# A change to a kernel

A Trainium2 kernel in raw Bass. Each change is traced through the code before it is run; then its result is given, and at the end why.

## The inputs

From the reference program:

~~~python
kernel_name = 'mk_macaron_d1_jaxref_r8_ea4a94'
~~~

The reference program's inputs, by name, type and shape:

~~~text
L0_attn_x: float32 [4, 1024, 128]
L0_attn_w_down_q: float32 [64, 128]
L0_attn_w_down_kv: float32 [64, 128]
L0_attn_w_up_q: float32 [1024, 64]
L0_attn_w_up_k: float32 [1024, 64]
L0_attn_w_up_v: float32 [1024, 64]
L0_attn_w_out: float32 [128, 1024]
L0_attn_ln_scale: float32 [128]
L0_attn_ln_bias: float32 [128]
L0_ffn_Wg: float32 [8, 128, 128]
L0_ffn_Wu: float32 [8, 128, 128]
L0_ffn_Wd: float32 [8, 128, 128]
L0_ffn_Wr: float32 [128, 8]
L0_ffn_temperature: float32 [1]
~~~

## The kernel

This version passes the check below. Parts that the changes do not touch are left out, as marked.

~~~python
from contextlib import ExitStack
import numpy as np
import concourse.bass as bass
from concourse import mybir
F32 = mybir.dt.float32
F16 = mybir.dt.float16
ALU = mybir.AluOpType
ACT = mybir.ActivationFunctionType
AX = mybir.AxisListType
B, S, D = 4, 1024, 128
H, DH = 16, 64
E, I = 8, 128
P = 128
T = B * S
NT = T // P
NQ = T // 512
TB = S // P
PAIRS = H // 2
UNITS = B * PAIRS
GROUPS = UNITS // 2
HALF = H * DH // 2
EPS = 1e-5
ZONE_LOW = float(0.5 - np.log(4.0 / 3.0))
CENTER = float(1.0 / np.e)
Z_LOW = float(np.log(ZONE_LOW / (1.0 - ZONE_LOW)))
MAX_SCALE = 64.0
def rope_tables():
    inv_freq = 1.0 / 10000.0 ** (np.arange(0, DH, 2, dtype=np.float32) / DH)
    freqs = np.outer(np.arange(S, dtype=np.float32), inv_freq)
    cos = np.concatenate([np.cos(freqs), np.cos(freqs)], -1)[:, ::2]
    sin = np.concatenate([np.sin(freqs), np.sin(freqs)], -1)[:, ::2]
    return np.stack([np.tile(cos.T[:DH // 2], (4, 1)), np.tile(sin.T[:DH // 2], (4, 1))], 1).astype(np.float32)
def up_columns(wq, wk):
    four = np.stack([np.transpose(w)[:, i::2] for w in (wq, wk) for i in range(2)], 1)
    return np.concatenate([four, four], 0)
def build(nc, x, wg, wu, wd, wr, temp, wdq, wdkv, wup_in, wuv, wo, lns, lnb, rope, out):
    with ExitStack() as ctx:
        def sb(name, shape, dt=F32):
            return ctx.enter_context(nc.sbuf_tensor(name, shape, dt))
        def sem(name):
            return ctx.enter_context(nc.semaphore(name))
        ps = ctx.enter_context(nc.psum_tensor("ps", [P, 8, 512], F32))
        xg = sb("xg", [P, B + 2, TB, D])
        xs = xg[:, 1:B + 1].rearrange("p b t d -> p (b t) d")
        ident = sb("ident", [P, P])
        ident16 = sb("ident16", [P, P], F16)
        xt_hi = sb("xt_hi", [P, T], F16)
        xt_lo = sb("xt_lo", [P, T], F16)
        w_ffn = {n: (sb(n + "_hi", [P, E, P], F16), sb(n + "_lo", [P, E, P], F16)) for n in ("wg", "wu")}
        wd32 = sb("wd32", [P, E, P])
        wd_hi, wd_lo = sb("wd_hi", [P, E, P], F16), sb("wd_lo", [P, E, P], F16)
        wr_hi, wr_lo = sb("wr_hi", [P, E], F16), sb("wr_lo", [P, E], F16)
        rtemp = sb("rtemp", [P, 1])
        rev = sb("rev", [P, E])
        GT = (B + 2) * TB
        stat6 = sb("stat6", [P, GT, 6])
        m_dif = sb("mean_dif", [P, GT])
        tanh_bias = sb("tanh_bias", [P, 2])
        rstd, nmr, rstd2, rr, nmrr, rstd_1 = (
            sb(n, [P, GT]) for n in ("rstd", "minus_mean_rstd", "rstd2", "rstd_both", "minus_mean_both", "rstd_plus_1"))
        in_sbuf = sb("chain_temporaries", [P, 8, GT])
        in_psum = ps[:, 4, 0:8 * GT].rearrange("p (c n) -> p c n", c=8)
        cq_t, ckv_t = xt_hi, xt_lo
        CV = 2 * DH + 1
        cv_all = sb("cv_all", [P, NT, CV], F16)
        wc_hi = sb("wc_hi", [P, PAIRS, D], F16)
        wc_lo = sb("wc_lo", [P, PAIRS, D], F16)
        wup = sb("wup", [P, 4, 2, HALF], F16)
        wdn = sb("w_down_twice", [P, 2, 2, DH])
        lnsb = sb("lnsb", [P, 2])
        cs = sb("cs", [P, 2, S])
        big = 30 * 1024 - 800
        area = sb("area", [P, big])
        area_at = [0]
        def carve(n, dt=F32):
            words = n if dt is F32 else n // 2
            a = area[:, area_at[0]:area_at[0] + words]
            area_at[0] += words
            assert area_at[0] <= big, area_at
            return a if dt is F32 else a.bitcast(dt)
        FFN_WORDS, RING = 9 * 1024, 4
        area_at[0] = FFN_WORDS
        st = {n: carve(E * P) for n in ("wg", "wu")}
        st_up = carve(4 * HALF).rearrange("p (w n) -> p w n", w=4)
        st_v = carve(PAIRS * DH)
        st_o = carve(PAIRS * D)
        st_r = carve(E)
        staging_end = area_at[0]
        s_x = [sem(f"x_loaded_{n}") for n in range(B)]
        s_w = [sem(n + "_loaded") for n in ("wr", "wg", "wu", "wd")]
# ... lines 91 to 101 left out
            def load_x(c):
                sp.dma_start(xs[:, 8 * c:8 * c + 8, :], x_v[:, 8 * c:8 * c + 8, :]).then_inc(s_x[c], 16)
# ... lines 104 to 113 left out
        def load_scalar(act):
            act.dma_start(rtemp[:, 0:1], temp.rearrange("(p a) -> p a", a=1).broadcast_to([P, 1])).then_inc(s_small, 16)
            for r in range(2):
                act.dma_start(wdn[:, 0, r, :], wdq).then_inc(s_small, 16)
                act.dma_start(wdn[:, 1, r, :], wdkv).then_inc(s_small, 16)
            act.dma_start(lnsb[:, 0:1], lns.rearrange("(p a) -> p a", a=1)).then_inc(s_small, 16)
            act.dma_start(lnsb[:, 1:2], lnb.rearrange("(p a) -> p a", a=1)).then_inc(s_small, 16)
            act.dma_start(st_v.rearrange("p (j r) -> p j r", j=PAIRS), wuv.rearrange("(j p) r -> p j r", p=P)).then_inc(s_small, 16)
            act.dma_start(st_o.rearrange("p (j d) -> p j d", j=PAIRS), wo.rearrange("(j p) d -> p j d", p=P)).then_inc(s_small, 16)
        def high_half(act, n):
            src, hi, _ = split[n]
            act.wait_ge(s_w[n], 16)
            nc.scalar.copy(hi, src).then_inc(s_hi, 1)
        def low_halves(pool):
            for n, (src, hi, lo) in enumerate(split):
                pool.wait_ge(s_w[n], 16)
                pool.wait_ge(s_hi, n + 1)
                nc.gpsimd.tensor_tensor(lo, src, hi, ALU.subtract).then_inc(s_lo, 1)
        def identities(pool):
            nc.gpsimd.memset(ident[:], 0.0).then_inc(s_idz, 1)
            nc.gpsimd.memset(ident16[:], 0.0).then_inc(s_idz, 1)
            pool.wait_ge(s_idz, 2)
            for m in (ident, ident16):
                nc.gpsimd.affine_select(out=m[:], in_=m[:], compare_op=ALU.not_equal, fill=1.0, base=0,
                                        pattern=[[-1, P]], channel_multiplier=1).then_inc(s_id, 1)
            pool.wait_ge(s_id, 2)
            nc.gpsimd.memset(cv_all[:, :, DH:DH + 1], 1.0).then_inc(s_c0, 1)
        def constants(v):
            nc.vector.memset(tanh_bias[:, 0:1], (0.5 - CENTER) * 0.5 / 0.1).then_inc(s_c0, 1)
            nc.vector.memset(tanh_bias[:, 1:2], (0.5 - CENTER) * 0.5 / 0.3).then_inc(s_c0, 1)
            for e in range(E):
                nc.vector.memset(rev[:, e:e + 1], float(E - e)).then_inc(s_c0, 1)
            nc.vector.memset(xg[:, 0], 0.0).then_inc(s_c0, 1)
            nc.vector.memset(xg[:, B + 1], 0.0).then_inc(s_c0, 1)
            nc.vector.memset(mm[:], 0.0).then_inc(s_mmz, 1)
        def latent_out_product(pe):
            for g in range(2):
                for hh in range(2):
                    rows = slice(64 * hh, 64 * hh + 64)
                    for j in range(4 * g, 4 * g + 4):
                        last = nc.tensor.matmul(ps[rows, 6 + g, D * (j % 4):D * (j % 4) + D], st_v[rows, DH * j:DH * j + DH],
                                                st_o[rows, D * j:D * j + D], start=True, stop=True)
                last.then_inc(s_wc, 1)
        def latent_out_high(act, g):
            act.wait_ge(s_wc, g + 1)
            nc.scalar.copy(wc_hi[:, 4 * g:4 * g + 4, :], ps[:, 6 + g, :].rearrange("p (j d) -> p j d", d=D)).then_inc(s_wch, 1)
        def latent_out_low(v, g):
            v.wait_ge(s_wch, g + 1)
            nc.vector.tensor_tensor(wc_lo[:, 4 * g:4 * g + 4, :], ps[:, 6 + g, :].rearrange("p (j d) -> p j d", d=D),
                                    wc_hi[:, 4 * g:4 * g + 4, :], ALU.subtract).then_inc(s_wcr, 1)
        def up_high(act, w):
            act.wait_ge(s_up, 16)
            nc.scalar.copy(wup[:, w, 0, :], st_up[:, w, :]).then_inc(s_uph, 1)
        def down_high(act, n):
            act.wait_ge(s_w[3], 16)
            nc.scalar.copy(wd_hi[:, 4 * n:4 * n + 4, :], wd32[:, 4 * n:4 * n + 4, :]).then_inc(s_wdh, 1)
        def down_low(pool, n):
            pool.wait_ge(s_wdh, n + 1)
            part = slice(4 * n, 4 * n + 4)
            nc.gpsimd.tensor_tensor(wd_lo[:, part, :], wd32[:, part, :], wd_hi[:, part, :], ALU.subtract).then_inc(s_wdl, 1)
        def up_low(pool, n):
            pool.wait_ge(s_uph, n + 1)
            nc.gpsimd.tensor_tensor(wup[:, n, 1, :], st_up[:, n, :], wup[:, n, 0, :], ALU.subtract).then_inc(s_upl, 1)
        def inverse_root(link, v_eps, minus_half, root, tmp, result):
            i32 = mybir.dt.int32
            link(lambda: nc.vector.tensor_scalar(root.bitcast(i32), v_eps.bitcast(i32), -0.5, float(0x5F3759DF), ALU.mult, ALU.add))
            link(lambda: nc.vector.tensor_scalar(minus_half, v_eps, -0.5, None, ALU.mult), 2)
            for n in range(3):
                link(lambda: nc.vector.tensor_tensor(tmp, minus_half, root, ALU.mult))
                link(lambda: nc.vector.tensor_tensor(tmp, tmp, root, ALU.mult))
                link(lambda n=n: nc.vector.scalar_tensor_tensor(result if n == 2 else root, tmp, 1.5, root, ALU.add, ALU.mult))
        def chain(v, s, base):
            at = [0]
            def link(make, back=1):
                done = base + (at[0] + 1 - back)
                if done > 0:
                    v.wait_ge(s, done)
                make().then_inc(s, 1)
                at[0] += 1
            return link, at
        def norm(v, g, groups, s_chain, base, s_done, home, twice=False):
            link, at = chain(v, s_chain, base)
            at_g = slice(g * TB, (g + groups) * TB)
            rt, nm, rt2, both, nmb, plus1, md = (t[:, at_g] for t in (rstd, nmr, rstd2, rr, nmrr, rstd_1, m_dif))
            ms, vs, md_, m_, var_, v_e, m_h, tm = (home[:, c, at_g] for c in range(8))
            m_e = stat6[:, at_g, 1]
            def stats(n):
                xj = xg[:, g + n // TB, n % TB, :]
                at[0] += 1
                nc.vector.bn_stats(stat6[:, g * TB + n, :], xj).then_inc(s_chain, 1)
            made = []
            def do(make, back=1):
                made.append(lambda: link(make, back))
            do(lambda: nc.vector.tensor_reduce(ms, stat6[:, at_g, 1:5:3], AX.X, ALU.add))
            do(lambda: nc.vector.tensor_reduce(vs, stat6[:, at_g, 2:6:3], AX.X, ALU.add), 2)
            do(lambda: nc.vector.scalar_tensor_tensor(md, m_e, 2.0, ms, ALU.mult, ALU.subtract), 2)
            do(lambda: nc.vector.scalar_tensor_tensor(md_, m_e, 2.0, ms, ALU.mult, ALU.subtract), 3)
            do(lambda: nc.vector.tensor_scalar(m_, ms, 0.5, None, ALU.mult), 4)
            do(lambda: nc.vector.scalar_tensor_tensor(md, md_, 0.25, md, ALU.mult, ALU.mult), 2)
            do(lambda: nc.vector.scalar_tensor_tensor(var_, vs, 1.0 / D, md, ALU.mult, ALU.add))
            do(lambda: nc.vector.tensor_scalar(v_e, var_, EPS, None, ALU.add))
            inverse_root(do, v_e, m_h, rt, tm, rt)
            if twice:
                do(lambda: nc.vector.tensor_tensor(v_e, var_, rt, ALU.mult))
                do(lambda: nc.vector.tensor_tensor(v_e, v_e, rt, ALU.mult))
                do(lambda: nc.vector.tensor_scalar(v_e, v_e, EPS, None, ALU.add))
                inverse_root(do, v_e, m_h, rt2, tm, var_)
                do(lambda: nc.vector.tensor_tensor(both, var_, rt, ALU.mult))
                do(lambda: nc.vector.scalar_tensor_tensor(nmb, m_, -1.0, both, ALU.mult, ALU.mult))
            count = TB * groups + len(made)
            def last():
                assert at[0] == count, at
                v.wait_ge(s_chain, base + count)
                if twice:
                    nc.vector.tensor_scalar(plus1, rt, 1.0, None, ALU.add)
                nc.vector.scalar_tensor_tensor(nm, m_, -1.0, rt, ALU.mult, ALU.mult).then_inc(s_done, 1)
            return [lambda n=n: stats(n) for n in range(TB * groups)] + made + [last], base + count
        area_at[0] = 0
        qk = {n: carve(4 * S, F16).rearrange("p (u h n) -> p u h n", u=2, h=2) for n in ("Q1", "K1")}
# ... lines 233 to 237 left out
        def clear(v, n):
            if n > 8:
                v.wait_ge(s_qz, 8)
                nc.vector.memset(qk["K2"][64:65, (n - 9) // 2, (n - 9) % 2, :], -MAX_SCALE).then_inc(s_qz, 1)
                return
            if n < 8:
                t_ = qk[("Q2", "K2")[n // 4]][:, (n // 2) % 2, n % 2, :]
            else:
                t_ = cx
            nc.vector.memset(t_, 0.0).then_inc(s_qz, 1)
# ... lines 248 to 262 left out
        rsum = carve(4)
        mm = sb("max_columns", [P, 2, P])
        s_mf, s_mr = sem("misc_filled"), sem("misc_read")
        s_rc, s_rh, s_rl = sem("rotated_sum"), sem("rotated_hi"), sem("rotated_lo")
# ... lines 267 to 272 left out
        def ffn(name, at):
# ... lines 274 to 284 left out
            def temporaries(p):
                bank, small = (6, ps[:, 7, 256:256 + 3 * TB]) if p == 0 and not first else (5, ps[:, 4, 8 * GT:8 * GT + 3 * TB])
                parts = ps[:, bank, :].rearrange("p (c n) -> p c n", n=TB * E)
                return (parts[:, 0:2, :], parts[:, 2:4, :], *(parts[:, c, :].rearrange("p (t e) -> p t e", e=E) for c in range(4, 8)),
                        *(small[:, TB * c:TB * c + TB] for c in range(3)))
# ... lines 290 to 302 left out
            w_out = nc.dram_tensor(name + "_w_rows_in_dram", (B, E, S), F32).ap()
# ... lines 304 to 309 left out
            def low_by_pool(i):
                return i % 16 in (6, 8, 10) and i < 16 * B - 1
            def low_ready(i):
                mine = sum(low_by_pool(n) for n in range(i + 1))
                return (s_hlp, mine) if low_by_pool(i) else (s_hl, i + 1 - mine)
            s_y = sem(name + "_y_added")
            (g_hi, g_lo), (u_hi, u_lo) = (w_ffn[n] for n in ("wg", "wu"))
            ROUTE_LINKS, WC_AT = 25, 14
# ... lines 318 to 320 left out
            def transposed(p, a):
                return 6 if first and p == 0 and a == 1 else 5 if not first and p > 0 else 7
            def turns(body):
                for t in range(B):
                    body(t, t == B - 1)
            def sync(sp):
                o_v = out.rearrange("(n p) d -> p n d", p=P)
                def weights_to_all(i, t, k):
                    if k == 0:
                        sp.wait_ge(s_wo, 16 * (t + 1))
                    if i < by_product:
                        return
                    if i >= RING:
                        sp.wait_ge(s_gw, i - (RING - 1))
                    row = w_out[t, k % E, 512 * (k // E):512 * (k // E) + 512].unsqueeze(0)
                    sp.dma_start(w_all[:, i % RING, :], row.broadcast_to([P, 512])).then_inc(s_wa[i % RING], 16)
                def rows_out(t):
                    sp.wait_ge(s_wt, t + 1)
                    sp.dma_start(w_out[t].rearrange("e (n q) -> (e n) q", q=P), w_rows[0:E * TB, t % 2, :]).then_inc(s_wo, 16)
                def write_out(n0, n1, added):
                    sp.wait_ge(s_y, added)
                    sp.dma_start(o_v[:, n0:n1, :], xs[:, n0:n1, :]).then_inc(s_out, 16)
                def turn(t, last):
                    for k in range(16):
                        weights_to_all(t * 16 + k, t, k)
                        if not last and k == (15 if first else 15):
                            rows_out(t + 1)
                        if not first and t > 0 and k == 8:
                            write_out(TB * (t - 1), TB * t, 2 * t + 1)
                def end():
                    if first:
                        sp.wait_ge(s_rope, 16)
                    else:
                        write_out(TB * (B - 1), TB * (B - 1) + 4, 2 * B)
                        write_out(TB * (B - 1) + 4, TB * B, 2 * B + 1)
                        sp.wait_ge(s_out, (B + 1) * 16)
                start = [lambda: load_sync(sp)] if first else []
                return start + [lambda: rows_out(0)], [lambda: turns(turn), end]
            def tensor(pe, early=()):
                def transpose(p, a):
                    pe.wait_ge(s_xn, 2 * p + (a + 1))
                    if a == 1 and not (first and p == 0):
                        pe.wait_ge(s_xlo, 2 * p + 1)
                    elif first and p > 0:
                        pe.wait_ge(s_y, 2 * p - 1)
                    elif p > 0:
                        pe.wait_ge(s_wt, p)
                    for j in range(4):
                        last = nc.tensor.transpose(ps[:, transposed(p, a), P * j:P * j + P], xn[:, a, j, :], ident[:])
                    last.then_inc(s_xT, 1)
                def router(p):
                    pe.wait_ge(s_xlo, 2 * p + 2)
                    if not first and p > 0:
                        pe.wait_ge(s_y, 2 * p - 1)
                    for j in range(TB):
                        cols = bass.ds(p * S + P * j, P)
                        for k, (a, b) in enumerate(((xt_hi, wr_hi), (xt_hi, wr_lo), (xt_lo, wr_hi))):
                            last = nc.tensor.matmul(ps[:, 7, E * j:E * j + E], a[:, cols], b[:],
                                                    start=(j == 0 and k == 0), stop=(k == 2), skip_group_check=True)
                    last.then_inc(s_z, 1)
                def weight_rows(p):
                    pe.wait_ge(s_routed, p + 1)
                    if first and p > 0:
                        pe.wait_ge(s_y, 2 * p)
                    nc.tensor.transpose(ps[0:E * TB, 6 if first or p == 0 else 5, 0:P], w_by_expert.rearrange("p e t -> p (e t)"), ident[:]).then_inc(s_wr, 1)
                def row_on_all(k):
                    if k == 0:
                        pe.wait_ge(s_wt, 1)
                    for j in range(4):
                        one = ident[0:E * TB, TB * k + j:TB * k + j + 1].broadcast_to([E * TB, P])
                        last = nc.tensor.matmul(ps[:, row_bank[k], P * j:P * j + P], one, w_rows[0:E * TB, 0, :],
                                                start=(j == 0), stop=True, skip_group_check=True)
                    last.then_inc(s_row, 1)
                def gate_up(i, t, k):
                    e, b = k % E, k % 2
                    cols = bass.ds(t * S + 512 * (k // E), 512)
                    for w_h, w_l, bank, read, done in ((g_hi, g_lo, 0, s_si, s_g), (u_hi, u_lo, 2, s_hw, s_u)):
                        if not (t == 0 and k < 2):
                            pe.wait_ge(read, i - 1)
                        o = ps[:, bank + b, :]
                        nc.tensor.matmul(o, w_h[:, e, :], xt_hi[:, cols], start=True, stop=False)
                        nc.tensor.matmul(o, w_h[:, e, :], xt_lo[:, cols], start=False, stop=False)
                        nc.tensor.matmul(o, w_l[:, e, :], xt_hi[:, cols], start=False, stop=True).then_inc(done, 1)
                def down(i, t, k, last_turn):
                    e, b = k % E, k % 2
# ... lines 406 to 417 left out
                    for j in range(4):
                        o, tokens = ps[:, 6 + k // E, P * j:P * j + P], slice(P * j, P * j + P)
                        if first:
                            last = nc.tensor.matmul(o, hw[:, b, tokens], wd32[:, e, :], start=(e == 0 and j == 0), stop=(e == E - 1),
                                                    skip_group_check=True)
                        else:
                            nc.tensor.matmul(o, hw_hi[:, i % 3, tokens], wd_hi[:, e, :], start=(e == 0 and j == 0), stop=False,
                                             skip_group_check=True)
                            nc.tensor.matmul(o, hw_hi[:, i % 3, tokens], wd_lo[:, e, :], start=False, stop=False, skip_group_check=True)
                            last = nc.tensor.matmul(o, hw_lo[:, i % 3, tokens], wd_hi[:, e, :], start=False, stop=(e == E - 1),
                                                    skip_group_check=True)
                    last.then_inc(s_dn, 1)
                def turn(t, last):
# ... lines 431 to 454 left out
                    if last and not first:
                        down(t * 16 + 14, t, 14, True)
                        down(t * 16 + 15, t, 15, True)
                if first:
                    def weights_ready(n):
                        pe.wait_ge(s_lo, n)
                    def product():
                        pe.wait_ge(s_small, 144)
                        pe.wait_ge(s_xlo, 2)
                        pe.wait_ge(s_zr, 1)
                        latent_out_product(pe)
                    def banks_ready():
                        pe.wait_ge(s_wcr, 2)
                        pe.wait_ge(s_w[3], 16)
# ... lines 469 to 477 left out
                def normed(p, a):
                    act.wait_ge(s_rstd, min(p + 1, 3) if first else 1 + p // 3)
                    if p > 0:
                        act.wait_ge(s_xT, 2 * p + (a - 1))
                    for j in range(4):
                        n = 4 * a + j
                        xj = xg[:, bass.ds(p + 1, 1), n, :].rearrange("p b d -> p (b d)")
                        at_n = bass.ds((p + 1) * TB + n, 1)
                        last = nc.scalar.activation(xn[:, a, j, :], xj, ACT.Identity, scale=rstd[:, at_n], bias=nmr[:, at_n])
                    last.then_inc(s_xn, 1)
                def hi(p, a):
                    act.wait_ge(s_xT, 2 * p + (a + 1))
                    nc.scalar.copy(xt_hi[:, bass.ds(p * S + 512 * a, 512)], ps[:, transposed(p, a), :]).then_inc(s_xhi, 1)
                def tanh_z(p):
                    act.wait_ge(s_zr, p + 1)
                    nc.scalar.activation(th, z, ACT.Tanh, scale=0.5).then_inc(s_th, 1)
                def tanh_dist(p):
                    act.wait_ge(s_th, p + 1)
                    th_ = th.rearrange("p t e -> p (t e)")
                    for m, width in enumerate((0.1, 0.3)):
                        nc.scalar.activation(t01[:, m], th_, ACT.Tanh, scale=0.5 * 0.5 / width,
                                             bias=tanh_bias[:, m:m + 1]).then_inc(s_tt, 1)
                    act.wait_ge(s_tt, 2 * p + 2)
                    nc.scalar.activation(temporaries(p)[0], t01, ACT.Abs, scale=0.5).then_inc(s_ex, 1)
                def rows(p):
                    act.wait_ge(s_wr, p + 1)
                    nc.scalar.copy(w_rows[0:E * TB, p % 2, :], ps[0:E * TB, 6 if first or p == 0 else 5, 0:P]).then_inc(s_wt, 1)
                def silu(i, t, k):
                    act.wait_ge(s_g, i + 1)
                    if i >= 2:
                        act.wait_ge(s_gw, i - 1)
                    nc.scalar.activation(gate[:, k % 2, :], ps[:, k % 2, :], ACT.Silu).then_inc(s_si, 1)
# ... lines 510 to 537 left out
                def half_normed():
                    act.wait_ge(s_xn, 1)
                    act.wait_ge(s_xnd, 1)
                    act.sem_inc(s_xn, 1)
                def tanhs():
                    tanh_z(0)
                    tanh_dist(0)
# ... lines 545 to 578 left out
            def vector(v):
                def lo(p, a):
                    v.wait_ge(s_xhi, 2 * p + (a + 1))
                    cols = bass.ds(p * S + 512 * a, 512)
                    nc.vector.tensor_tensor(xt_lo[:, cols], ps[:, transposed(p, a), :], xt_hi[:, cols], ALU.subtract).then_inc(s_xlo, 1)
                def logits(p):
                    v.wait_ge(s_z, p + 1)
                    nc.vector.tensor_scalar(z, ps[:, 7, 0:TB * E].rearrange("p (t e) -> p t e", e=E), rtemp[:, 0:1],
                                            None, ALU.mult).then_inc(s_zr, 1)
                def wide(t):
                    return t.unsqueeze(2).broadcast_to([P, TB, E])
                def flat(t):
                    return t.rearrange("p t e -> p (t e)")
# ... lines 592 to 599 left out
                    def do(make, back=1):
                        parts.append(lambda: link(make, back))
# ... lines 602 to 628 left out
                    def normalized():
                        assert at[0] == ROUTE_LINKS, at
                        v.wait_ge(s_rc, p * ROUTE_LINKS + ROUTE_LINKS)
                        tt(w_by_expert.rearrange("p e t -> p t e"), w, wide(r7), ALU.mult).then_inc(s_routed, 1)
                    return parts + [normalized]
                def add_y(t, a):
                    v.wait_ge(s_dn, t * 16 + (10 if a == 0 else 2))
                    xq = xg[:, bass.ds(t + (1 - a), 1), 4 * a:4 * a + 4, :].rearrange("p b t d -> p (b t) d")
                    y_ = ps[:, 6 + a, :].rearrange("p (t d) -> p t d", d=D)
                    nc.vector.scalar_tensor_tensor(xq, y_, 0.5, xq, ALU.mult, ALU.add).then_inc(s_y, 1)
                norm_at = [0]
                def low_half(i):
                    v.wait_ge(s_hh, i + 1)
                    if i > 0:
                        v.wait_ge(s_dn, i)
                    nc.vector.tensor_tensor(hw_lo[:, i % 3, :], hw[:, i % 2, :], hw_hi[:, i % 3, :], ALU.subtract).then_inc(s_hl, 1)
                def weighted_here(k):
                    v.wait_ge(s_si, k + 1)
                    v.wait_ge(s_row, k + 1)
                    nc.vector.tensor_tensor(gw[:, k, :], gate[:, k, :], ps[:, row_bank[k], :], ALU.mult).then_inc(s_gw, 1)
                def turn(t, last):
# ... lines 650 to 652 left out
                    if not last:
# ... lines 654 to 657 left out
                        if t == 0:
                            jobs.append((norm(v, *((3, 2) if first else (4, 1)), s_ch, norm_at[0], s_rstd, in_psum)[0],
                                         {0: 4, 2: 4, 3: 4, 4: 4, 5: 4, 11: 5, 12: 5, 13: 5, 14: 5}))
                        for parts, n_after in jobs:
# ... lines 662 to 666 left out
                    if first and t >= 2:
                        parts, an_at[0] = norm(v, *((1, 2) if t == 2 else (3, 1)), s_an, an_at[0], s_ann, in_psum, True)
                        parts[0] = lambda stats=parts[0]: (v.wait_ge(s_y, 2 * t + 1), stats())
                        for k in range(1, 16):
# ... lines 671 to 699 left out
                def rest():
                    turns(turn)
                    if not first:
                        low_half(16 * B - 1)
                    add_y(B, 1)
                if not first:
                    parts, norm_at[0] = norm(v, 1, 3, s_ch, 0, s_rstd, ps[:, 6, 0:8 * GT].rearrange("p (c n) -> p c n", c=8))
                    return parts + [lambda: lo(0, 0), lambda: lo(0, 1), lambda: logits(0)] + route(0), [rest]
                def normed_here():
                    v.wait_ge(s_rstd, 1)
                    for n in range(4, TB):
                        at_n = slice(TB + n, TB + n + 1)
                        last = nc.vector.tensor_scalar(xn[:, 1, n - 4, :], xg[:, 1, n, :], rstd[:, at_n], nmr[:, at_n], ALU.mult, ALU.add)
                    last.then_inc(s_xnd, 1)
                def start():
                    constants(v)
                    v.wait_ge(s_x[0], 16)
                    parts, at_ = norm(v, 1, 1, s_ch, 0, s_rstd, in_psum)
                    for f in parts:
                        f()
# ... lines 720 to 727 left out
                    v.wait_ge(s_c0, 13)
                    norm_parts, norm_at[0] = norm(v, 2, 1, s_ch, at_, s_rstd, in_psum)
                    route_parts = route(0)
                    for f in norm_parts[:TB]:
                        f()
                    for n, f in enumerate(route_parts):
# ... lines 734 to 736 left out
                    latent_out_low(v, 1)
                    for f in norm_parts[TB:]:
                        f()
                    for c in (2, 3):
                        v.wait_ge(s_x[c], 16)
                return [start], [rest]
            return (sync, tensor, scalar, gpsimd, vector), (s_si, s_hw, s_y)
        s_out = sem("out_written")
        s_an, s_ann = sem("attention_norm_chain"), sem("attention_norms")
        an_at = [0]
        (first_sync, first_tensor, first_scalar, first_gpsimd, first_vector), (s_si1, s_hw1, s_y1) = ffn("f1", 0)
        s_yr, s_yn, s_yT = sem("y_residual"), sem("yn_done"), sem("yT_done")
        s_h32 = sem("h32_done")
        s_lat, s_lhi, s_llo = sem("latents_product"), sem("latents_hi"), sem("latents_lo")
        spare = p_lo.rearrange("p s n -> p (s n)").bitcast(F32)
        yn = spare[:, 0:1024].rearrange("p (s j d) -> p s j d", s=2, j=4)
        h32 = spare[:, 1024:2048].rearrange("p (s n) -> p s n", s=2)
        SUMS, CASTS, LOWS = {1: (6, 1), 7: (7, 0), 9: (7, 1), 15: (8, 0)}, {2: 6, 10: 7}, {3: (6, 0), 5: (6, 1), 11: (7, 0), 13: (7, 1)}
        CHUNKS = 4 * GROUPS
        STEPS = 16
        def tiles(kind, off, hd, *span):
            return [(kind, off, hd, i) for i in range(*span)]
        letters = {"a": tiles("A", 0, 1, 10, 16), "b": tiles("A", 1, 0, 16), "c": tiles("A", 1, 1, 10),
                   "r": [("R", n, 0, i) for n in (7, 8) for i in range(2)],
                   "T": tiles("OT", -1, 0, 2), "P": tiles("OP", -1, 0, 2), "m": tiles("M", 0, 1, 1), "n": tiles("M", 1, 0, 1)}
        of_letter = {c: list(tiles_) for c, tiles_ in letters.items()}
        pe_order = ("axapayq apxaqay xTpqym pTxqryb xybpq rpbxqy bxPbpyqbP xpbybq bxbybpq bxbypbq bxcybpq pxncqcy rxcypq pcrxyq cxcpqy xcpcqcy").split()
        dve_order = ("aaaL aSCaa TtLm Ttrb bL rbS bPbLbPC bb bbb LbbSb bCcbL ncc rc LcrS cc LCccc").split()
        plan = {s: [letters[c].pop(0) for c in step if c not in "xypq"] for s, step in enumerate(pe_order)}
        assert not any(letters.values())
        letters = {"r": [("R", n, 0, i) for n in range(7) for i in range(2)], "a": tiles("A", 0, 0, 16), "m": tiles("M", 0, 0, 1),
                   "b": tiles("A", 0, 1, 10)}
        pe_start = "trrlrrrrtrtrltrrrlrtlataaablaaaaaaaabtalralababmbbbrbSbb"
        dve_start = "lrrlrrrrNNrrrrNrlNlraaalabaaaaaaaablalraababmbbblrbbb"
        act_start = "nfnnhfhncxfcfnchfxxcnhfnxhnxxhfxcxfhhc"
        pool_start = "ssoossssooossooossssoooos"
        before = [letters[c].pop(0) for c in pe_start if c in letters]
        assert not any(letters.values())
        read_before = {item: n + 1 for n, item in enumerate(before)}
        after = [("OT", -1, 0, 0), ("OT", -1, 0, 1), ("OP", -1, 0, 0), ("OP", -1, 0, 1)]
        def items(s, left):
            u = UNITS - 1 - left
            return [i for i in plan[s] if (2 * u + i[1] < CHUNKS if i[0] == "R" else i[1] <= left)]
        def read_by(item, left):
            return [i for s in range(STEPS) for i in items(s, left)].index(item) + 1
        def buffer_of(c):
            return ((c // 4) % 2, 2)[(c // 2) % 2], slice(512 * (c % 2), 512 * (c % 2) + 512)
        def rotation_read(c):
            if c < 7:
                return read_before[("R", c, 0, 1)]
            u = (c - 7) // 2
            n = len(before) + sum(len(items(s, UNITS - 1 - v)) for v in range(u) for s in range(STEPS))
            return n + read_by(("R", c - 2 * u, 0, 1), UNITS - 1 - u)
        def run_units(prologue, unit):
            prologue()
            n = len(before)
            for u in range(UNITS):
                left = UNITS - 1 - u
                unit(u, u % 2, left, n, n % 2)
                n += sum(len(items(s, left)) for s in range(STEPS))
            return n
        (sync, tensor, scalar, gpsimd, vector), _ = ffn("f2", ra_at)
        LATE_PE, LATE_ACT = {7: 2, 8: 1, 14: 1}, {6: 2, 7: 1, 8: 1, 9: 1, 14: 1}
        EARLY_DVE = {s: 1 for s in range(4, 16)}
        LATE_DVE = {1: 4, 2: 14, 3: 2, 6: 1, 8: 1, 9: 4, 10: 6, 11: 4, 12: 2, 13: 4, 14: 7}
        with nc.Block() as block:
            @block.tensor
            def _(pe):
                late, second = tensor(pe)
                def misc(item, u, k, n, par, ot_read=None):
# ... lines 807 to 811 left out
                    if kind == "R":
# ... lines 813 to 818 left out
                        src = (cq_t, ckv_t)[kind_][:, t0:t0 + 512]
                        nc.tensor.matmul(bank, wup[:, which, 0, j0:j0 + P], src, start=True, stop=False)
                        last = nc.tensor.matmul(bank, wup[:, which, 1, j0:j0 + P], src, start=False, stop=True)
                    elif kind == "A":
                        if i == 0:
# ... lines 824 to 826 left out
                        last = nc.tensor.matmul(bank, qk["Q1"][:, slot, hd, P * qt:P * qt + P],
                                                qk["K1"][:, slot, hd, 512 * kh:512 * kh + 512], start=True, stop=True)
                    elif kind == "M":
                        pe.wait_ge(s_mm, w * 2 + (hd + 1))
# ... lines 831 to 835 left out
                    else:
                        pe.wait_ge(s_oh, u * 2 + (i + 1))
                        pe.wait_ge(s_mr, ot_read[i])
                        for t in range(4):
                            a = [c_[:, 4 * i + t, :] for c_ in (cxt_hi, cxt_lo)]
                            for m, (x_, y_) in enumerate(((0, 0), (0, 1), (1, 0))):
                                last = nc.tensor.matmul(bank[:, P * t:P * t + P], a[x_], (wc_hi, wc_lo)[y_][:, w % PAIRS, :],
                                                        start=(t == 0 and m == 0), stop=(m == 2), skip_group_check=True)
                    last.then_inc(s_mf, 1)
                def scores(u, k, s, kk):
                    hd, qh, kt = s // 8, (s // 4) % 2, 2 * (s % 4) + kk
                    if s % 8 == 0 and kk == 0:
                        pe.wait_ge(s_mrow, (u * 2 + (hd + 2)) * 16)
                    o = ps[:, 2 * (s % 2) + kk, :]
                    keys, qs = slice(P * kt, P * kt + P), slice(512 * qh, 512 * qh + 512)
                    nc.tensor.matmul(o, qk["K1"][:, k, hd, keys], qk["Q1"][:, k, hd, qs], start=True, stop=False)
                    return nc.tensor.matmul(o, qk["K2"][:, k, hd, keys], qk["Q2"][:, k, hd, qs], start=False, stop=True)
                def pv(u, k, s, kk):
                    kt = 2 * (s % 4) + kk
                    g = u * STEPS + s
                    latents = cv_all[:, (u // PAIRS) * TB + kt, :]
                    if kk == 0:
                        if s % 4 == 0:
                            pe.wait_ge(s_cx, u * 4 + (s // 4 + 1))
                        if g % 2 == 1:
                            pe.wait_ge(s_pd, (g + 1) // 2)
                        pe.wait_ge(s_pp, g + 1)
                    for j in range(4):
                        c = 512 * kk + P * j
                        o = ps[:, 4 + (s // 4) % 2, (DH + 1) * j:(DH + 1) * (j + 1)]
                        first = kt == 0 and j == 0
                        nc.tensor.matmul(o, p_hi[:, s % 4, c:c + P], latents[:, 0:DH + 1], start=first, stop=False,
                                         skip_group_check=True)
                        nc.tensor.matmul(o[:, 0:DH], p_hi[:, s % 4, c:c + P], latents[:, DH + 1:CV], start=False,
                                         stop=False, skip_group_check=True)
                        last = nc.tensor.matmul(o, p_lo[:, s % 4, c:c + P], latents[:, 0:DH + 1], start=False,
                                                stop=(kt == 7), skip_group_check=True)
                    return last
                def transposes(q):
                    pe.wait_ge(s_yn, q + 1)
                    if q >= 1:
                        pe.wait_ge(s_h32, q)
                    for j in range(4):
                        last = nc.tensor.transpose(ps[:, 0, P * j:P * j + P], yn[:, q % 2, j, :], ident[:])
                    last.then_inc(s_yT, 1)
                def latents(q):
                    pe.wait_ge(s_h32, q + 1)
                    if q >= 2:
                        pe.wait_ge(s_llo, 3 * (q - 1))
                    for k in range(2):
                        nc.tensor.matmul(ps[:, 2 + 2 * k + q % 2, :], wdn[:, k].rearrange("p r n -> p (r n)"), h32[:, q % 2, :],
                                         start=True, stop=True).then_inc(s_lat, 1)
                    if q >= 1:
                        pe.wait_ge(s_llo, 3 * q)
                    for j in range(4):
                        last = nc.tensor.matmul(ps[:, 1, DH * j:DH * j + DH], h32[:, q % 2, P * j:P * j + P], wdn[:, 1, 0, :],
                                                start=(j == 0), stop=True, skip_group_check=True)
                    last.then_inc(s_lat, 1)
                def transposes_early():
                    pe.wait_ge(s_si1, 16 * B - 1)
                    transposes(0)
                def latents_early():
                    pe.wait_ge(s_hw1, 16 * B - 1)
                    pe.wait_ge(s_si1, 16 * B)
                    pe.wait_ge(s_ann, 2)
                    latents(0)
                for part in sum(first_tensor(pe, (transposes_early, latents_early)), []):
                    part()
                def prologue():
                    todo, qt, ql = list(before), 1, 1
                    pe.wait_ge(s_y1, 2 * B + 1)
                    pe.wait_ge(s_uph, 4)
                    pe.wait_ge(s_upl, 4)
                    for c in pe_start:
                        if c == "t":
                            transposes(qt)
                            qt += 1
                        elif c == "l":
                            latents(ql)
# ... lines 915 to 931 left out
                            def first_half(t=t, v_=v_, k_=k_, g=g):
                                pe.wait_ge(s_e16, g + 1)
                                pe.wait_ge(s_e32, g + 1)
                                scores(v_, k_, t, t % 2)
                            def second_half(t=t, v_=v_, k_=k_, g=g):
                                if t % 2:
                                    pe.wait_ge(s_pd, (g + 1) // 2)
                                scores(v_, k_, t, 1 - t % 2).then_inc(s_s, 1)
# ... lines 940 to 969 left out
            def _(v):
# ... lines 971 to 973 left out
                def misc(item, u, k, n, par):
# ... lines 975 to 996 left out
                    elif kind == "OT":
                        c_ = slice(4 * i, 4 * i + 4)
                        nc.vector.tensor_copy(cxt_hi[:, c_, :], bank.rearrange("p (t n) -> p t n", t=4)).then_inc(s_oh, 1)
                    else:
                        grp = (u + (off + PAIRS)) // PAIRS
                        xo = xg[:, bass.ds(grp, 1), 4 * i:4 * i + 4, :].rearrange("p b t d -> p (b t) d")
                        nc.vector.tensor_tensor(xo, xo, bank.rearrange("p (t d) -> p t d", d=D), ALU.add).then_inc(s_mr, 1)
                def context_low(item, u, par):
                    i = item[3]
                    c_ = slice(4 * i, 4 * i + 4)
                    v.wait_ge(s_oh, u * 2 + (i + 1))
                    nc.vector.tensor_tensor(cxt_lo[:, c_, :], ps[:, 6 + par, :].rearrange("p (t n) -> p t n", t=4), cxt_hi[:, c_, :],
                                            ALU.subtract).then_inc(s_mr, 1)
                def low(g, s):
                    v.wait_ge(s_ea, (g + 1) // 2)
                    v.wait_ge(s_e16, g + 1)
                    nc.vector.tensor_tensor(p_lo[:, s % 4, 0:512], ps[:, 2, :], p_hi[:, s % 4, 0:512],
                                            ALU.subtract).then_inc(s_pd, 1)
                def latents_low(q):
                    cols = slice(512 * q, 512 * q + 512)
                    for k, dst in enumerate((cq_t, ckv_t)):
                        v.wait_ge(s_lhi, 3 * q + k + 1)
                        nc.vector.tensor_tensor(dst[64:128, cols], ps[64:128, 2 + 2 * k + q % 2, :], dst[64:128, cols],
                                                ALU.subtract).then_inc(s_llo, 1)
                    v.wait_ge(s_lhi, 3 * q + 3)
                    cvt = cv_all[:, 4 * q:4 * q + 4, :]
                    both = ps[:, 1, 0:256].rearrange("p (t r) -> p t r", r=DH)
                    nc.vector.tensor_tensor(cvt[:, :, DH + 1:CV], both, cvt[:, :, 0:DH], ALU.subtract).then_inc(s_llo, 1)
                def prologue():
                    v.sem_inc(s_cx, 2)
                    v.wait_ge(s_y1, 2 * B + 1)
                    v.wait_ge(s_rope, 16)
                    norm_parts = norm(v, B, 1, s_an, an_at[0], s_ann, in_sbuf, True)[0]
                    todo, ql = list(before), 0
                    for c in dve_start:
                        if c == "N":
                            for part in norm_parts[:11]:
                                part()
                            del norm_parts[:11]
                        elif c == "l":
                            latents_low(ql)
                            ql += 1
                        else:
                            n = len(before) - len(todo)
                            misc(todo.pop(0), 0, 0, n, n % 2)
                    assert not todo and ql == NQ and not norm_parts
                def row_sums(u, grp):
                    o = ps[:, 4 + grp % 2, 0:4 * (DH + 1)].rearrange("p (t r) -> p t r", r=DH + 1)
                    v.wait_ge(s_pv, u * STEPS + (4 * grp + 4))
                    v.wait_ge(s_cx, u * 4 + (grp + 2))
                    nc.vector.reciprocal(rsum, o[:, :, DH]).then_inc(s_rs, 1)
                def context(u, grp):
                    hd, qh = grp // 2, grp % 2
                    o = ps[:, 4 + grp % 2, 0:4 * (DH + 1)].rearrange("p (t r) -> p t r", r=DH + 1)
                    v.wait_ge(s_rs, u * 4 + (grp + 1))
                    nc.vector.tensor_tensor(cx[:, 4 * qh:4 * qh + 4, DH * hd:DH * hd + DH], o[:, :, 0:DH],
                                            rsum.unsqueeze(2).broadcast_to([P, 4, DH]), ALU.mult).then_inc(s_cx, 1)
                def unit(u, k, left, n, par):
                    for s in range(STEPS):
                        todo = items(s, left)
                        grp = (u, s // 4 - 1) if s > 3 else (u - 1, 3)
                        for c in dve_order[s]:
# ... lines 1059 to 1092 left out
            def _(act):
# ... lines 1094 to 1096 left out
                def exps(g, s):
                    act.wait_ge(s_s, g + 1)
                    if g > 3:
                        act.wait_ge(s_pv, g - 3)
                    sc = ps[:, 2 * (s % 2):2 * (s % 2) + 2, :].rearrange("p b n -> p (b n)")
                    nc.scalar.activation(p_hi[:, s % 4, :], sc, ACT.Exp, scale=0.125).then_inc(s_e16, 1)
                    if s % 2 == 0:
                        nc.scalar.activation(p32_even[:, (s // 2) % 2, :], sc, ACT.Exp, scale=0.125).then_inc(s_e32, 1)
                    else:
                        nc.scalar.activation(p32_odd[:, (s // 2) % 2, :], ps[:, 3, :], ACT.Exp, scale=0.125).then_inc(s_e32, 1)
                        act.wait_ge(s_e16, g + 1)
                        nc.scalar.activation(ps[:, 2, :], ps[:, 2, :], ACT.Exp, scale=0.125).then_inc(s_ea, 1)
                def rot_hi(c):
                    act.wait_ge(s_rc, 2 * (c + 1))
                    group, kind = c // 4, (c // 2) % 2
                    if kind == 0 and group >= 2:
                        for done in s_sq[0] + s_sq[1]:
                            act.wait_ge(done, (group - 1) * 48)
                    if kind == 1 and group >= 1:
                        for done in s_sk[0] + s_sk[1]:
                            act.wait_ge(done, group * 48)
                    b_, h_ = buffer_of(c)
                    nc.scalar.copy(r_hi[:, b_, :, h_], rc[:, c % 2]).then_inc(s_rh, 1)
                def normed(q):
                    if q >= 2:
                        act.wait_ge(s_yT, q - 1)
                    if q % 2 == 0 and q != 2:
                        act.wait_ge(s_ann, max(1, q // 2))
                    for j in range(4):
                        n = 4 * q + j
                        last = nc.scalar.activation(yn[:, q % 2, j, :], xs[:, n, :], ACT.Identity,
                                                    scale=rr[:, TB + n:TB + n + 1], bias=nmrr[:, TB + n:TB + n + 1])
                    last.then_inc(s_yn, 1)
                def residual(q):
                    act.wait_ge(s_yn, q + 1)
                    for n in range(4 * q, 4 * q + 4):
                        nc.scalar.activation(xs[:, n, :], xs[:, n, :], ACT.Identity, scale=rstd_1[:, TB + n:TB + n + 1],
                                             bias=nmr[:, TB + n:TB + n + 1]).then_inc(s_yr, 1)
                def affine(q):
                    act.wait_ge(s_yT, q + 1)
                    if q >= 2:
                        act.wait_ge(s_lat, 3 * (q - 1))
                    nc.scalar.activation(h32[:, q % 2, :], ps[:, 0, :], ACT.Identity, scale=lnsb[:, 0:1],
                                         bias=lnsb[:, 1:2]).then_inc(s_h32, 1)
                def latents_high(q):
                    cols = slice(512 * q, 512 * q + 512)
                    for k, dst in enumerate((cq_t, ckv_t)):
                        act.wait_ge(s_lat, 3 * q + k + 1)
                        nc.scalar.copy(dst[:, cols], ps[:, 2 + 2 * k + q % 2, :]).then_inc(s_lhi, 1)
                    act.wait_ge(s_lat, 3 * q + 3)
                    both = ps[:, 1, 0:256].rearrange("p (t r) -> p t r", r=DH)
                    nc.scalar.copy(cv_all[:, 4 * q:4 * q + 4, 0:DH], both).then_inc(s_lhi, 1)
                def prologue():
                    act.wait_ge(s_small, 144)
                    done = dict.fromkeys("nxfhc", 0)
                    for c in act_start:
                        {"n": normed, "x": residual, "f": affine, "h": latents_high, "c": rot_hi}[c](done[c])
                        done[c] += 1
                    assert [done[c] for c in "nxfhc"] == [NQ, NQ, NQ, NQ, 6]
                    exps(0, 0)
                def unit(u, k, left, n, par):
                    for s in range(STEPS):
                        if s + 1 < STEPS or left >= 1:
                            exps(u * STEPS + (s + 1), (s + 1) % STEPS)
                        if s in CASTS and 2 * u + CASTS[s] < CHUNKS:
                            rot_hi(2 * u + CASTS[s])
                        if left == 0:
                            for _ in range(LATE_ACT.get(s, 0)):
                                late.pop(0)()
# ... lines 1166 to 1173 left out
                def low(g, s):
                    pool.wait_ge(s_e32, g + 1)
                    pool.wait_ge(s_e16, g + 1)
                    c0, src = (512, p32_odd) if s % 2 else (0, p32_even)
                    nc.gpsimd.tensor_tensor(p_lo[:, s % 4, c0:], src[:, (s // 2) % 2, :], p_hi[:, s % 4, c0:],
                                            ALU.subtract).then_inc(s_pp, 1)
                def rot_sum(c, i):
                    pool.wait_ge(s_mr, rotation_read(c))
                    if c >= 2:
                        pool.wait_ge(s_rl, 2 * (c - 1))
                    nc.gpsimd.tensor_tensor(rc[:, c % 2, i, :], ra[:, c % 2, i, :], rb[:, c % 2, i, :],
                                            (ALU.subtract, ALU.add)[i]).then_inc(s_rc, 1)
                def rot_lo(c, i):
                    pool.wait_ge(s_rh, c + 1)
                    b_, h_ = buffer_of(c)
                    nc.gpsimd.tensor_tensor(r_lo[:, b_, i, h_], rc[:, c % 2, i, :], r_hi[:, b_, i, h_],
                                            ALU.subtract).then_inc(s_rl, 1)
                def prologue():
                    done = dict.fromkeys("so", 0)
                    for c in pool_start:
                        {"s": rot_sum, "o": rot_lo}[c](done[c] // 2, done[c] % 2)
                        done[c] += 1
                    assert [done[c] for c in "so"] == [13, 12]
                def unit(u, k, left, n, par):
                    for s in range(STEPS):
                        low(u * STEPS + s, s)
                        for table, work in ((SUMS, rot_sum), (LOWS, rot_lo)):
                            if s in table and 2 * u + table[s][0] < CHUNKS:
                                work(2 * u + table[s][0], table[s][1])
# ... lines 1203 to 1210 left out
                def stack(w, slot, hd, kind):
                    group, head = w // 2, 2 * (w % 2) + hd
                    sp.wait_ge(s_rh, 4 * group + 2 * kind + 2)
                    sp.wait_ge(s_rl, 2 * (4 * group + 2 * kind + 2))
                    b_ = buffer_of(4 * group + 2 * kind)[0]
                    hi, lo = (t[32 * head:32 * head + 32, b_].rearrange("p c n -> p (c n)") for t in (r_hi, r_lo))
                    if kind == 0:
                        moves = (("Q1", 0, hi), ("Q1", 64, lo), ("Q2", 0, hi))
                    else:
                        moves = (("K1", 0, hi), ("K1", 64, hi), ("K2", 0, lo))
                    for name_, row, src in moves:
                        sp.dma_start(qk[name_][row:row + 64, slot, hd, :], src).then_inc((s_sq, s_sk)[kind][slot][hd], 16)
                def max_row(slot, hd, read):
                    sp.wait_ge(s_mr, read)
                    sp.dma_start(qk["Q2"][64:65, slot, hd, :], mt[0:8, hd, :]).then_inc(s_mrow, 16)
                def prologue():
                    sp.sem_inc(s_mrow, 16)
                    for w in range(2):
                        for kind in range(2):
                            for hd in range(2):
                                stack(w, w, hd, kind)
                    max_row(0, 0, read_before[("M", 0, 0, 0)])
# ... lines 1233 to 1250 left out
_INS = ["x", "wg", "wu", "wd", "wr", "temp", "wdq", "wdkv", "wup", "wuv", "wo", "lns", "lnb", "rope"]
def kernel(L0_attn_x, L0_attn_w_down_q, L0_attn_w_down_kv, L0_attn_w_up_q, L0_attn_w_up_k, L0_attn_w_up_v, L0_attn_w_out,
# ... lines 1253 to 1263 left out
    for n in _INS:
        a = np.ascontiguousarray(given[n])
        arrays["in_" + n] = a
        args.append(nc.dram_tensor("in_" + n, a.shape, mybir.dt.from_np(a.dtype), kind="ExternalInput").ap())
    args.append(nc.dram_tensor("out_x", (T, D), F32, kind="ExternalOutput").ap())
# ... lines 1269 to 1272 left out
~~~

## The check

Each version is built for the chip and then run in the instruction-level simulator with its race detector on. The run must end, and the outputs must be finite and agree with the reference within bounds. A version can fail by a data race, a semaphore race, a deadlock, NaN or inf, wrong values, a read of memory that it has not written, or a refusal by the build. The simulator fills memory that was never written with NaN and refuses most reads of bytes that still belong to an earlier tile. The race detector takes semaphore waits and drains, with what follows from them, as order. Queue order serves between TensorE's matmuls and transposes, except in the row-tile case below; on another engine it does not order a compute instruction's write after an earlier compute instruction's read, whatever the distance. It also counts as data races, when nothing orders them, two engines on one PSUM bank and 32-partition quadrant, reads included; two matmuls from different row tiles of one tiling mode into one bank and quadrant; and two Pool instructions in which different Q7 cores both read or both write the same 16 partitions, the cores being counted from each operand's start partition. A wait on an engine's compute instruction covers its earlier compute instructions. Most reads of SBUF or PSUM bytes last written under another tensor's name are refused, padding included.

## Change 1, to the kernel above

~~~diff
--- before.py
+++ after.py
@@ -58,7 +58,6 @@
         tanh_bias = sb("tanh_bias", [P, 2])
         rstd, nmr, rstd2, rr, nmrr, rstd_1 = (
             sb(n, [P, GT]) for n in ("rstd", "minus_mean_rstd", "rstd2", "rstd_both", "minus_mean_both", "rstd_plus_1"))
-        in_sbuf = sb("chain_temporaries", [P, 8, GT])
         in_psum = ps[:, 4, 0:8 * GT].rearrange("p (c n) -> p c n", c=8)
         cq_t, ckv_t = xt_hi, xt_lo
         CV = 2 * DH + 1
@@ -195,7 +194,8 @@
             link, at = chain(v, s_chain, base)
             at_g = slice(g * TB, (g + groups) * TB)
             rt, nm, rt2, both, nmb, plus1, md = (t[:, at_g] for t in (rstd, nmr, rstd2, rr, nmrr, rstd_1, m_dif))
-            ms, vs, md_, m_, var_, v_e, m_h, tm = (home[:, c, at_g] for c in range(8))
+            at_h = at_g if home.shape[2] == GT else slice(0, TB * groups)
+            ms, vs, md_, m_, var_, v_e, m_h, tm = (home[:, c, at_h] for c in range(8))
             m_e = stat6[:, at_g, 1]
             def stats(n):
                 xj = xg[:, g + n // TB, n % TB, :]
@@ -767,7 +767,7 @@
         letters = {"r": [("R", n, 0, i) for n in range(7) for i in range(2)], "a": tiles("A", 0, 0, 16), "m": tiles("M", 0, 0, 1),
                    "b": tiles("A", 0, 1, 10)}
         pe_start = "trrlrrrrtrtrltrrrlrtlataaablaaaaaaaabtalralababmbbbrbSbb"
-        dve_start = "lrrlrrrrNNrrrrNrlNlraaalabaaaaaaaablalraababmbbblrbbb"
+        dve_start = "lrrlrrrrrrlNrNrNrNlraaalabaaaaaaaablalraababmbbblrbbb"
         act_start = "nfnnhfhncxfcfnchfxxcnhfnxhnxxhfxcxfhhc"
         pool_start = "ssoossssooossooossssoooos"
         before = [letters[c].pop(0) for c in pe_start if c in letters]
@@ -882,6 +882,8 @@
                     pe.wait_ge(s_h32, q + 1)
                     if q >= 2:
                         pe.wait_ge(s_llo, 3 * (q - 1))
+                    if q == 4:
+                        pe.wait_ge(s_ann, 3)
                     for k in range(2):
                         nc.tensor.matmul(ps[:, 2 + 2 * k + q % 2, :], wdn[:, k].rearrange("p r n -> p (r n)"), h32[:, q % 2, :],
                                          start=True, stop=True).then_inc(s_lat, 1)
@@ -1026,7 +1028,7 @@
                     v.sem_inc(s_cx, 2)
                     v.wait_ge(s_y1, 2 * B + 1)
                     v.wait_ge(s_rope, 16)
-                    norm_parts = norm(v, B, 1, s_an, an_at[0], s_ann, in_sbuf, True)[0]
+                    norm_parts = norm(v, B, 1, s_an, an_at[0], s_ann, ps[:, 2, 0:8 * TB].rearrange("p (c n) -> p c n", c=8), True)[0]
                     todo, ql = list(before), 0
                     for c in dve_start:
                         if c == "N":
~~~

### Trace

**1. The hunks.**
- `in_sbuf` ("chain_temporaries", [P, 8, 48] F32) is removed.
- `norm` picks its eight temporaries with `at_h`: `at_g` if `home.shape[2] == GT`, else `slice(0, TB * groups)`.
- `dve_start` moves two `r` and one `l` ahead of the norm chunks `N`.
- `latents(q)` on TensorE gains `pe.wait_ge(s_ann, 3)` for q = 4.
- The attention prologue's norm (group B = 4) takes `ps[:, 2, 0:64]`, PSUM bank 2, as home.

**2. Indices.** GT = 6·8 = 48. `in_psum` and the second ffn's bank 6 home have shape [P, 8, 48], so they keep `at_g`. The new home is [P, 8, 8] and `slice(0, 8)` fits. `rt`, `md`, `stat6` still use `at_g` = 32..39. Eight disjoint 8-column fields lie inside 64 words of one 2 KiB bank. Closed.

**3. Are the operands legal in PSUM?** The Trainium skill's PSUM page allows VectorE one tensor input from PSUM and 4-byte writes.
- `md` takes `m_e` (SBUF) and `ms`; its square step takes `md_` and `md` (SBUF).
- `var_` takes `vs` and `md`.
- In `inverse_root`, `minus_half` or `tmp` pairs with `root`, which is `rt` or `rt2` in SBUF.
- `both` takes `var_` and `rt`; `nmb` takes `m_` and `both`; `nm` takes `m_` and `rt`.

Each has one PSUM tensor, and all are fp32 or int32. Legal.

**4. String counts.** Parts: 8 stats + 8 + 11 + 3 + 11 + 2 + 1 last = 44 = 4·11, and the new string has four `N`. Its `r`s before the fourth `l` are 2+6+3 = 11, against 2+4+4+1 = 11 before. From there the tail is identical, so `assert not todo and ql == NQ and not norm_parts` holds.

**5. Who holds bank 2 when the chain starts?** `latents(q)` writes bank 2 for even q. DVE runs l0, rr, l1, rrrrrr, l2, N. `latents_low(2)` waits `s_lhi` 7, 8, 9; the ACT copy of bank 2 is the seventh, itself behind `s_lat` 7. Thus TensorE's write and ACT's read of q = 2 are done.

VectorE's own read of `ps[64:128, 2, :]` remains: is the write of `ms` ordered after it? The first `N` issues eight `bn_stats`, then the reduce, whose `link` waits `s_an` at base + 8. Those stats follow `latents_low(2)`, and a wait on them covers it. Later links wait on the newest increment or on a lag that matches their operands: `md_` has back 3 for `ms`, and `m_` has back 4. No race.

**6. Who touches bank 2 next?** PE order is t1 rr l1 rrrr t2 r t3 r l2 t4 rrr l3 r l4. Transposes use bank 0 and l3 uses 3, 5 and 1. ACT's `affine` reads bank 0 and `latents_high(3)` reads 3, 5, 1. The next bank 2 write is l4, k = 0. Its old wait `s_llo` 9 covers only `latents_low(2)`, while the chain runs beyond that. The new wait `s_ann` 3 covers it: turns t = 2 and t = 3 give two increments, and this norm's `last` gives the third, on `nm`, the final reader of `m_`. The l6 write comes later still. Closed by `pe.wait_ge(s_ann, 3)`.

**7. Can the new wait or order close a cycle?** `s_ann` 3 needs DVE through its eleventh `r`. PE has issued 12 `r` before l4. DVE l2 needs ACT h2, which follows n4 (`s_ann` 2, `s_yT` 3) and c2. c2 needs `s_rc` 6 from Pool, needing `s_mr` 6; DVE has 8 items by then. DVE items 7 and 8 (c = 3) would reuse the c = 1 buffers, released at `s_rc` 4; Pool reaches this after o(0), which needs ACT c0, ahead of h2 and dependent on neither. Items 9 and 10 need c = 2 sums. Item 11 (c = 5) needs c = 3 sums, behind o(2,0) and ACT c2, already passed. The exact waits of `misc` are left out. PE l3 needs `s_llo` 9, from DVE l2, before any `N`. l4 also needs `s_llo` 12: DVE l3 follows the last `N` and needs h3, from PE l3, issued earlier. No cycle.

**8. Later data.** `normed(6)` waits `s_ann` 3 and sits after f5, which needs t5, which is after l4. `residual(6)` and `residual(7)` overwrite batch 3 only afterwards, so the later stats still read unmodified `xg[:, 4]`. The unsignalled `plus1` is covered by `nm`'s increment.

**9. Accumulation state.** Vector writes leave `has_written` alone, and l4's matmul has `start=True`, so the temporaries are overwritten.

**10. Weighing.** The riskiest access is the chain in bank 2 against l4's matmul, closed by `s_ann` 3; its start is closed by the stats' `s_an` wait. No fault was found, so the version should run clean, with the left-out `misc` waits as the residual doubt.

Verdict before the run: it passes the check (chance of passing: 90 in 100).

### Result

The version passed the check. It also gave the right result on a Trainium2 chip.

## Why change 1 passed

A near version failed with a data race:

~~~text
PsumBankConflict: PSUM bank conflict (core 0): DVE WRITE(ps) and the earlier PE WRITE(ps) both use PSUM bank 1, partitions 0-31, and nothing orders them: the earlier instruction is PE instruction #846 and engine DVE is only synchronized with PE instructions through #828.
Prior Instruction I-1163 :  PE Matmult out=[dt.float32@ps_set+704:[[4096, 128], [1, 64]]] in=[dt.float32@w_down_twice_set+128:[[256, 128], [1, 64]], dt.float32@area_set+10624:[[29920, 128], [1, 128]]] start_tensor_calc=False stop_tensor_calc=True tile_size=(128, 128) tile_position=(0, 0)  update:S[latents_product]++1
[cut]
~~~

From that version to this one:

~~~diff
--- before.py
+++ after.py
@@ -768,5 +768,5 @@
                    "b": tiles("A", 0, 1, 10)}
         pe_start = "trrlrrrrtrtrltrrrlrtlataaablaaaaaaaabtalralababmbbbrbSbb"
-        dve_start = "lrrlrrrrNNrrrrNrlNlraaalabaaaaaaaablalraababmbbblrbbb"
+        dve_start = "lrrlrrrrrrlNrNrNrNlraaalabaaaaaaaablalraababmbbblrbbb"
         act_start = "nfnnhfhncxfcfnchfxxcnhfnxhnxxhfxcxfhhc"
         pool_start = "ssoossssooossooossssoooos"
@@ -883,4 +883,6 @@
                     if q >= 2:
                         pe.wait_ge(s_llo, 3 * (q - 1))
+                    if q == 4:
+                        pe.wait_ge(s_ann, 3)
                     for k in range(2):
                         nc.tensor.matmul(ps[:, 2 + 2 * k + q % 2, :], wdn[:, k].rearrange("p r n -> p (r n)"), h32[:, q % 2, :],
@@ -1027,5 +1029,5 @@
                     v.wait_ge(s_y1, 2 * B + 1)
                     v.wait_ge(s_rope, 16)
-                    norm_parts = norm(v, B, 1, s_an, an_at[0], s_ann, ps[:, 1, 256:512].rearrange("p (c n) -> p c n", c=8), True)[0]
+                    norm_parts = norm(v, B, 1, s_an, an_at[0], s_ann, ps[:, 2, 0:8 * TB].rearrange("p (c n) -> p c n", c=8), True)[0]
                     todo, ql = list(before), 0
                     for c in dve_start:
~~~

The change moves the group-B norm's temporaries from SBUF into PSUM bank 2, `ps[:, 2, 0:8 * TB]`. `latents(q)` also writes that bank for even q.

Two orders hold it:
- **Entry.** The third `l` of `dve_start` now precedes every `N`. `latents_low(2)` waits for `s_lhi` 7 to 9, so TensorE's product and ScalarE's copy are finished. The chain's first PSUM write then waits for the eight `bn_stats`, which covers VectorE's own earlier read.
- **Exit.** The next bank 2 writer is `latents(4)`. `pe.wait_ge(s_ann, 3)` holds it until the norm's last instruction, the final reader of `m_`.

Between them PE issues `latents(3)`, which uses banks 3, 5 and 1.

The near version put the home at `ps[:, 1, 256:512]`, ran the first two `N` after only two `l`, and lacked the wait. Every `latents(q)` writes `ps[:, 1, 0:256]` in its third product. The message names such a write, `ps_set+704`, which is column 192 of bank 1 (j = 3). The columns are disjoint, yet bank and quadrant are shared. In the printed DVE prologue only the norm chain writes `ps`, so the DVE side is a chain write. Counted on from #828 as the end of PE's sixth `r`, #846 is the last matmul of `latents(2)`. The deciding rule, one bank and quadrant for two engines only when ordered, is in the message and in the Trainium skill's PSUM page.

The trace in hindsight. The forecast was right. Steps 5 and 6 decided it, with the entry through `latents_low(2)` and the exit through `s_ann` 3.

Step 6 is false in "l3 r l4": `pe_start` gives l3 r t5 l4. Step 8 is false in "t5, which is after l4": t5 comes directly before l4. Its conclusion stands without that, since `normed(6)` waits for `s_ann` max(1, 3) = 3, and `residual(6)` waits for `s_yn` 7.

The recounts hold: 44 parts, 11 `r` before the fourth `l`, 12 PE `r` before l4.

Step 7 rested partly on left-out `misc` waits; the clean run settles that doubt about a cycle.

To carry over. When temporaries move into a PSUM bank that another engine uses in rotation, list every writer and reader of the whole bank around that window, disjoint columns included. Then find the wait that orders the entry, the wait that holds the next writer, and check that the new wait closes no cycle.
